# A change to a kernel

A Trainium2 kernel in raw Bass. Each change is traced through the code before it is run; then its result is given, and at the end why.

## The inputs

From the reference program:

~~~python
kernel_name = 'mk_recurrent_d2_jaxref_r8_6fe09d'
~~~

The reference program's inputs, by name, type and shape:

~~~text
L0_attn_x: float32 [2, 512, 256]
L0_attn_norm_scale: float32 [256]
L0_attn_in_proj_w: float32 [256, 1284]
L0_attn_conv_weight: float32 [4, 512]
L0_attn_conv_bias: float32 [512]
L0_attn_A_log: float32 [4]
L0_attn_dt_bias: float32 [4]
L0_attn_D: float32 [512]
L0_attn_out_proj_w: float32 [512, 256]
L0_ffn_gate_w: float32 [8, 256]
L0_ffn_fc1_w: float32 [8, 704, 256]
L0_ffn_fc2_w: float32 [8, 704, 256]
L0_ffn_proj_w: float32 [8, 256, 704]
L1_attn_Wq: float32 [2048, 256]
L1_attn_Wk: float32 [512, 256]
L1_attn_Wv: float32 [512, 256]
L1_attn_Wo: float32 [256, 2048]
L1_ffn_gamma: float32 [256]
L1_ffn_beta: float32 [256]
L1_ffn_weight: float32 [256, 256]
L1_ffn_bias: float32 [256]
L1_ffn_alpha: float32 [256]
~~~

## The kernel

This version passes the check below. Parts that the changes do not touch are left out, as marked.

~~~python
import concourse.bass as bass
from concourse import mybir
from contextlib import ExitStack
F32 = mybir.dt.float32
F32R = mybir.dt.float32r
BF16 = mybir.dt.bfloat16
U32 = mybir.dt.uint32
I32 = mybir.dt.int32
P = 128
BATCH, SEQ, C = 2, 512, 256
T = BATCH * SEQ
NT = T // P
TB = SEQ // P
KC = C // P
HALF = SEQ
DI, NH = 512, 4
NCH = DI // P
PROJ = 2 * DI + NH + 2 * P
DT0 = 2 * DI
B0, C0 = DT0 + NH, DT0 + NH + P
TAPS = 4
E, I = 8, 704
FULL = I // P
TAIL = I - FULL * P
NTAIL = E * TAIL // P
WM = 3 * C
FC2, PJ = C, 2 * C
H, KVH, HD = 32, 8, 64
GQ = H // KVH
GW = GQ * HD + 2 * HD
NR = GQ + 1
PAIRS = BATCH * GQ // 2
NCOL = P * TB * (TB + 1) // 2
PARAMS = {}
# ... lines 35 to 39 left out
NPARAM = _at
NCONST = 3 * P + E
NCOMB = E + NTAIL
NJ = 2 * T // P + E - 1
SLOTS = NJ * P
HC = FULL + 1
MASKED = -1e30
PROJS = [("ssm", m) for m in range(NCH)] + [("B", 0), ("C", 0)] + [("gate", m) for m in range(NCH)]
POFF = [P * j * (j + 1) // 2 for j in range(TB)]
SCORES = [[(0, 3, 0)], [(0, 2, 0), (0, 0, 3 * P)], [(0, 1, 0), (1, 1, 2 * P)], [(1, 3, 0)], [(1, 2, 0), (1, 0, 3 * P)]]
MASKS = [(3 * P, 3 * P), (2 * P, 2 * P), (P, 0), (3 * P, 3 * P), (2 * P, 2 * P)]
HEADS_AT = (3, 5)
TURNED = [[(0, 0, 0)], [(0, 1, 0), (0, 3, 3 * P)], [(1, 0, 0)], [(1, 1, 0), (1, 3, 3 * P)], [(0, 2, 0), (1, 2, 2 * P)]]
STEPS = 5 * PAIRS
LAG = 6
TO_V = 2
def schedule(kind):
    own = [(14, 0, "VO", 0, 0), (1, 8, "Kh", 1, 0), (2, 6, "Kl", 1, 0)]
    for r in range(PAIRS):
        for k in range(5):
            n = 5 * r + k
            own += [(n, 2, "S", r, k), (n, 4, "E", r, k), (n + LAG, 3, "T", r, k), (n + LAG + TO_V, 5, "A", r, k)]
        for h in range(2):
            own += [(5 * r + HEADS_AT[h], 5, "N", r, h)]
        own += [(5 * r + 4 + LAG + TO_V + 1, 1, "O", r, 0)]
    for b in range(BATCH):
        if kind != "first":
            own += [(10 * b + 2, 8, "Vh", b, 0), (10 * b + 3, 8, "Vl", b, 0)]
        for m in range(KC):
            own += [(10 * b + 9 + LAG + TO_V + 3 + m, 8.5, "W", b * KC + m, 0)]
    def half(i, n, slow):
        z = [(n, 8, "Q", i, 0), (n + 1, 8, "Q", i, 1), (n + 1, 8, "r", i, 0), (n + 2, 8, "r", i, 1), (n + 3, 6, "a", i, 0),
             (n + 4, 6, "a", i, 1), (n + 5, 8, "h", i, 0)]
        return z + [(n + 6, 6, "l", i, 0), (n + 6 + slow, 6, "l", i, 1)]
    ready = [(11, 8, "Kh", 2, 0), (12, 6, "Kl", 2, 0)]
    if kind == "first":
        ready += [(0, 7, "KW", 0, 0), (3, 0, "VQ", 0, 0)] + half(1, 0, 1) + half(2, 7, 0) + half(3, 13, 0)
        for b in range(BATCH):
            n = 3 + 7 * b
            for k in range(2):
                ready += [(n + k, 8.2, "Kq", b, k), (n + k + 1, 8.2, "Kr", b, k), (n + k + 4, 6.2, "Ka", b, k)]
        ready += [(1 + t, 8.95, "F", t, 0) for t in range(NT)]
        for k in range(KC * BATCH):
            ready += [(16 + k // 2, 8.4, "G", k, 0)]
    else:
        ready += [(0, 1, "VQ", 0, 0)] + half(2, 3, 0) + half(3, 13, 0)
    ends = [(4 + 2 * n, 8.6, "Z", n, 0) for n in range(KC * BATCH)]
    lists = {"first": [(own, False), (ready, False)], "middle": [(own, True), (own, False), (ready, False)],
             "last": [(own, True), (own, False)], "tail": [(own, True), (ends, False)]}[kind]
    picked = [(n - late * STEPS, p, late, op, i, k) for at, late in lists for n, p, op, i, k in at if (n >= STEPS) == late]
    return [z[2:] for z in sorted(picked, key=lambda z: z[:2])]
Q_MOVES = 4 * 16 * GQ
def q_moved(b, groups):
    return groups * Q_MOVES - (Q_MOVES // 2 if b == 0 else 0)
K_MOVES = 4 * 16
def layered_kernel(nc, x, params, consts, select, rope, w_in, w_out, w_moe, w_moe_tail, w_qkv, w_o, w_sign, out):
    ALU = mybir.AluOpType
    ACT = mybir.ActivationFunctionType
    AX = mybir.AxisListType
    ctx = ExitStack()
    with ctx:
        def sem(name):
            return ctx.enter_context(nc.semaphore(name))
        def sb(name, shape, dt=F32, scope=ctx):
            return scope.enter_context(nc.sbuf_tensor(name, shape, dt))
        bank = [ctx.enter_context(nc.psum_tensor(f"bank{i}", [P, HALF], F32)) for i in range(8)]
        cst = sb("cst", [P, NCONST])
        ident, upto, after = cst[:, 0:P], cst[:, P:2 * P], cst[:, 2 * P:3 * P]
# ... lines 108 to 126 left out
        def col(name, i=0):
            return par[:, PARAMS[name][0] + i:PARAMS[name][0] + i + 1]
        def cols(name):
            return par[:, PARAMS[name][0]:PARAMS[name][0] + PARAMS[name][1]]
# ... lines 131 to 168 left out
        BT = sb("BT", [P, T], F32, s1)
        CT = sb("CT", [P, T], F32, s1)
# ... lines 171 to 232 left out
        v_all = sb("v_all", [P, NT, KVH * HD], F32, s3)
        v_exp = sb("v_exp", [P, NT, HD], F32, s3)
        v_hi = sb("v_hi", [P, NT, 3 * HD], F32R, s3)
# ... lines 236 to 243 left out
        def k_mix(r, b):
            if r == 0:
                return prob[:, b, :, :].rearrange("p h n -> p (h n)")[:, 0:4 * HALF].rearrange("p (i j n) -> p i j n", i=2, j=2)
            return v_all[:, b * TB:(b + 1) * TB, :].rearrange("p (i j) n -> p i j n", i=2)
        s3.close()
        x_sorted = nc.dram_tensor("x_sorted", (SLOTS, C), F32, kind="Internal").ap()
        slot_row = nc.dram_tensor("slot_row", (SLOTS, 2), U32, kind="Internal").ap()
        y_rows = nc.dram_tensor("y_rows", (2 * T + SLOTS, C), F32, kind="Internal").ap()
        k_rows = nc.dram_tensor("k_rows", (KVH, HD // 2, 2, T), F32, kind="Internal").ap()
        v_rows = nc.dram_tensor("v_rows", (T, KVH * HD), F32, kind="Internal").ap()
        def sems(names):
            return (sem(n) for n in names.split())
# ... lines 256 to 287 left out
        v_full, v_copied, kx_full, kx_roped, kadd_done, k_in, khi_done, klo_done, vhi_done, vlo_done = sems(
            "v_full v_copied kx_full kx_roped kadd_done k_in khi_done klo_done vhi_done vlo_done")
# ... lines 290 to 301 left out
        def end_phase(eng):
            k = ends[eng.engine] = ends.get(eng.engine, 0) + 1
            eng.drain().then_inc(phase_done, 1)
            eng.wait_ge(phase_done, 5 * k)
        def stepper(eng, signal):
            n = [0]
            def then(ins):
                n[0] += 1
                ins.then_inc(signal, 1)
                eng.wait_ge(signal, n[0])
            return then
        vec = nc.vector
        TT, TS, STT = vec.tensor_tensor, vec.tensor_scalar, vec.scalar_tensor_tensor
# ... lines 315 to 317 left out
        def carried(c):
            return c - c // TB
        @block.sync
        def _(sp):
# ... lines 322 to 328 left out
            def load_wk(r, c, s, to):
                at = GQ * HD + s * HD // 2
                sp.dma_start(to.rearrange("p (g d) -> p g d", g=GQ),
                             w_qkv[r * GQ:(r + 1) * GQ, :, c, at:at + HD // 2].rearrange("g p d -> p g d")).then_inc(kv_in, 16)
# ... lines 333 to 351 left out
            def expert_rows(j):
                s = j % 3
                e = sp.value_load(owner[0:1, j:j + 1], min_val=0, max_val=E - 1)
                if j > 2:
                    sp.wait_ge(hid_full, 3 * j - 6)
                sp.dma_start(wm[:, s, :, 0:PJ], wv[bass.ds(e, 1), :, :, 0:PJ].rearrange("a i p n -> p (a i) n")).then_inc(expert_in[s], 16)
                for f in range(2):
                    sp.dma_start(wtl[:, s, :, f * TAIL:(f + 1) * TAIL],
                                 tails[bass.ds(e // 2, 1), bass.ds(e % 2, 1), :, 2 * f:2 * f + 2, :].rearrange(
                                     "a b p k q -> (a b p) k q")).then_inc(expert_in[s], 16)
            def expert_back(j):
                s = j % 3
                e = sp.value_load(owner[0:1, j:j + 1], min_val=0, max_val=E - 1)
                if j > 2:
                    sp.wait_ge(row_full, j - 2)
                sp.dma_start(wm[:, s, :, PJ:WM], wv[bass.ds(e, 1), :, :, PJ:WM].rearrange("a i p n -> p (a i) n")).then_inc(back_in[s], 16)
                sp.dma_start(ptl[TAIL:P, s, :], tail_rows[bass.ds(e // 2, 1), bass.ds(e % 2, 1), :, PJ:WM].rearrange(
                    "a b q n -> (a b q) n")).then_inc(back_in[s], 16)
# ... lines 370 to 376 left out
            sp.dma_start(xg[:, 4:NJ, :], xr[:, 4:NJ, :]).then_inc(xg_in[2], 16)
            with nc.allow_non_contiguous_dma(reason="one index and one weight per row"):
                sp.dma_start(to_row[:, :, :], slot_row.rearrange("(j p) a -> p j a", p=P)).then_inc(to_row_in, 16)
            expert_rows(2)
# ... lines 381 to 396 left out
            def move_q(g, b):
                hh = g * 2 + b
                for src, done in ((q_hi, qhi_done), (q_lo, qlo_done)):
                    at = 0 if src is q_hi else 2
                    sp.wait_ge(done, hh + 1 if at == 0 else hh * 2 + 2)
                    if at == 0 and g > 0:
                        sp.wait_ge(score_full, g * STEPS + (b * 10 + 10 - STEPS))
                    for i in range(2):
                        for h in range(2 if hh == 0 else 0, GQ):
                            sp.dma_start(qT[(at + i) * 32:(at + i + 1) * 32, b, h, :].bitcast(F32),
                                         src[h * 32:(h + 1) * 32, i, :].bitcast(F32)).then_inc(q_in[b], 16)
            def store_k(r, b):
                to = k_rows.rearrange("(r g) d i t -> r (g d) i t", r=2)[r, :, :, b * HALF:(b + 1) * HALF]
                sp.wait_ge(kadd_done, 4 * r + 2 * b + 2)
                sp.dma_start(to, k_mix(r, b)[:, :, 0, :]).then_inc(k_out[2 if r else b], 16)
            def spread_k(g, b):
                hh = g * 2 + b
                if hh > 0:
                    sp.wait_ge(klo_done, hh)
                for p in range(4):
                    src = k_rows[g, :, p % 2, b * HALF:(b + 1) * HALF] if g else k_mix(0, b)[0:32, p % 2, 0, :]
                    sp.dma_start(k_exp[p * 32:(p + 1) * 32, :], src).then_inc(k_in, 16)
            def load_v(g, b):
                sp.wait_ge(vlo_done, g * 2 + (b - 1))
                src = v_rows.rearrange("(t p) (g d) -> g p t d", p=P, d=HD)
                sp.dma_start(v_exp[:, b * TB:(b + 1) * TB, :], src[g, :, b * TB:(b + 1) * TB, :]).then_inc(v_in[b], 16)
            def load_wq(g):
                if g > 0:
                    sp.wait_ge(wqlo_done, g)
                for c in range(KC):
                    src = w_qkv[g, :, c, 0:GQ * HD]
                    for s in range(2):
                        sp.dma_start(wq_raw[:, c, s * P:(s + 1) * P].rearrange("p (h d) -> p h d", h=GQ),
                                     src.rearrange("p (h s d) -> p s h d", s=2, d=HD // 2)[:, s, :, :]).then_inc(wq_in, 16)
            def load_wo(g):
                if g > 0:
                    sp.wait_ge(wolo_done, g)
                sp.dma_start(wo_raw[:, :, :], w_o[g, :, :, :]).then_inc(wo_in, 16)
            load_wq(0)
            load_wo(0)
            for c in range(KC):
                for s in range(2):
                    load_wk(1, c, s, wk_raw[:, c, s * P:(s + 1) * P])
            def store_v(b):
                sp.wait_ge(v_copied, (b + 1) * TB)
                sp.dma_start(v_rows.rearrange("(t p) n -> p t n", p=P)[:, b * TB:(b + 1) * TB, :],
                             v_all[:, b * TB:(b + 1) * TB, :]).then_inc(v_out[b], 16)
            sp.wait_ge(kadd_done, 2)
            spread_k(0, 0)
            store_k(0, 0)
            move_q(0, 0)
            store_v(0)
            store_k(0, 1)
            spread_k(0, 1)
            store_v(1)
            load_wq(1)
            for b in range(BATCH):
                sp.wait_ge(v_out[b], 16)
            sp.wait_ge(k_out[0], 16)
            sp.wait_ge(k_out[1], 16)
            spread_k(1, 0)
            load_v(1, 0)
            load_wq(2)
            move_q(0, 1)
            store_k(1, 0)
            move_q(1, 0)
            store_k(1, 1)
            spread_k(1, 1)
            load_v(1, 1)
            load_wo(1)
            def group(g, more):
                move_q(g, 1)
                spread_k(g + 1, 0)
                load_v(g + 1, 0)
                if more:
                    load_wq(g + 2)
                move_q(g + 1, 0)
                spread_k(g + 1, 1)
                load_v(g + 1, 1)
                load_wo(g + 1)
# ... lines 477 to 480 left out
            for b in range(BATCH):
                sp.wait_ge(x_ready, NT // 2 + (b + 1) * TB // 2)
                ts = slice(b * TB, (b + 1) * TB)
                sp.dma_start(out.rearrange("(t p) c -> p t c", p=P)[:, ts, :], x_tok[:, ts, :]).then_inc(out_done, 16)
            sp.wait_ge(out_done, BATCH * 16)
        @block.vector
        def _(dve):
            then = stepper(dve, vstep)
            def norm_stats(src, ready=None):
                for t in range(NT):
                    if ready:
                        ready(t)
                    vec.bn_stats(stats[:, t, :], src[:, t, :]).then_inc(stat_ready, 1)
                norm_spread()
            def norm_spread():
                dve.wait_ge(stat_ready, NT * norms[0] + NT)
                for t in range(NT):
                    ins = vec.bn_aggr(mv[:, t, :], stats[:, t, :])
                    ins.then_inc(aggr_ready, 1)
                dve.wait_ge(aggr_ready, NT * norms[0] + NT)
                norms[0] += 1
            norms = [0]
            roots = [0]
            def rsqrt_asked(src, eps):
                TS(root_arg, src, eps, None, ALU.add).then_inc(var_ready, 1)
            def rsqrt_made(dst, ready=None):
                roots[0] += 1
                dve.wait_ge(root_ready, roots[0])
                then(vec.reciprocal(dst, root))
                then(TT(sv[:, 3, :], root_arg, dst, ALU.mult))
                then(TT(sv[:, 3, :], sv[:, 3, :], dst, ALU.mult))
                then(TS(sv[:, 3, :], sv[:, 3, :], -0.5, 1.5, ALU.mult, ALU.add))
                if ready:
                    TT(dst, dst, sv[:, 3, :], ALU.mult).then_inc(ready, 1)
                else:
                    then(TT(dst, dst, sv[:, 3, :], ALU.mult))
            def rsqrt(dst, src, eps):
                rsqrt_asked(src, eps)
                rsqrt_made(dst)
# ... lines 520 to 529 left out
            then(TT(sv[:, 7, :], rstd, rrms, ALU.mult))
            for src, scale, ready in ((h_tok, sv[:, 7, :], h_ready), (xn_tok, rstd, xn_ready)):
                for t in range(NT):
                    TS(src[:, t, :], x_tok[:, t, :], mv[:, t, 0:1], scale[:, t:t + 1], ALU.subtract, ALU.mult).then_inc(ready, 1)
            for k in range(KC * BATCH):
                b, c = k // KC, k % KC
                cs = slice(b * HALF, (b + 1) * HALF)
                dve.wait_ge(hi_done, k + 1)
                TT(hT_lo[:, c, cs], hT[:, c, cs], hT_hi[:, c, cs].bitcast(F32), ALU.subtract).then_inc(lo_done, 1)
# ... lines 539 to 605 left out
            def weigh_experts():
                dve.wait_ge(e2_ready, 1)
                then(TS(pr[:, 2, :], pr[:, 1, :], 1.0, None, ALU.add))
                dve.wait_ge(pool_ready, 5)
                vec.reciprocal(row_to[:, 0, :, 1].bitcast(F32), pr[:, 2, :]).then_inc(pr_ready, 1)
                dve.wait_ge(pr_ready, 1)
                TT(row_to[:, 1, :, 1].bitcast(F32), pr[:, 1, :], row_to[:, 0, :, 1].bitcast(F32), ALU.mult).then_inc(pr_ready, 1)
# ... lines 613 to 628 left out
            def lower_y(c):
                ts = slice(c * P, (c + 1) * P)
                dve.wait_ge(y_hi_done, c + 1)
                TT(y_lo[:, c % 3, :, :], gate[:, :, ts], y_hi[:, c % 3, :, :].bitcast(F32), ALU.subtract).then_inc(y_lo_done, 1)
            def residual(n):
                dve.wait_ge(s_full, n + 1)
                TT(s_tok[:, 2 * n:2 * n + 2, :], bank[6 + n % 2][:, :].rearrange("p (t c) -> p t c", c=C),
                   xn_tok[:, 2 * n:2 * n + 2, :], ALU.add).then_inc(s_part, 1)
# ... lines 637 to 650 left out
            def scan_back(c):
# ... lines 652 to 662 left out
                then(TT(dx[:, c % 2, :, :], yv, dx[:, c % 2, :, :], ALU.add))
                TT(gate[:, :, ts], dx[:, c % 2, :, :], gate[:, :, ts], ALU.mult).then_inc(y_ready, 1)
            for c in range(NT + 1):
                if c < NT:
# ... lines 667 to 680 left out
            def rows(j):
                dve.wait_ge(row_full, j + 1)
                if j > 1:
                    dve.wait_ge(row_out[j % 2], j // 2 * 16)
                TS(y_row[:, j % 2, :], bank[6][:, 0:C], to_row[:, j, 1:2].bitcast(F32), None, ALU.mult).then_inc(row_taken, 1)
            def centre_signs():
                dve.wait_ge(l1_in, 32)
                for i, (s, at) in enumerate(((0, 0), (1, 0), (1, HD // 2))):
                    vec.tensor_copy(rp4[:, i, :, :, :], rp[:, :, s, at:at + HD // 2].unsqueeze(2).to_broadcast(
                        [P, TB, 4, HD // 2])).then_inc(rp4_ready, 1)
                then(vec.reduce_sum(wst[:, :, 0:1], wsg, axis=AX.X))
                then(TS(wst[:, :, 1:2], wst[:, :, 0:1], 1.0 / C, None, ALU.mult))
                for m in range(KC):
                    TS(wcen[:, m, :], wsg[:, m, :], wst[:, m, 1:2], None, ALU.subtract).then_inc(wcen_ready, 1)
                TT(ab[:, :], cols("alpha"), cols("bias"), ALU.mult).then_inc(ab_ready, 1)
# ... lines 696 to 712 left out
            def mixed_pair(n):
                dve.wait_ge(pair_in[n], 32)
                ts = slice(2 * n, 2 * n + 2)
                TT(gate_y[:, ts, :], gy[:, 0, ts, :], gy[:, 1, ts, :], ALU.add).then_inc(mixed, 1)
            def add_pair(n):
                xt2, g2 = x_tok[:, 2 * n:2 * n + 2, :], gate_y[:, 2 * n:2 * n + 2, :]
                dve.wait_ge(gated, n + 1)
                then(TT(g2, g2, s_tok[:, 2 * n:2 * n + 2, :], ALU.mult))
                TT(xt2, xt2, g2, ALU.add).then_inc(x_ready, 1)
            def pair_stats(n):
                dve.wait_ge(x_ready, n + 1)
                for t in (2 * n, 2 * n + 1):
                    vec.bn_stats(stats[:, t, :], x_tok[:, t, :]).then_inc(stat_ready, 1)
# ... lines 726 to 742 left out
            def lower_norm(k):
                b, c = k // KC, k % KC
                cs = slice(b * HALF, (b + 1) * HALF)
                dve.wait_ge(hi_done, KC * BATCH + k + 1)
                TT(xnT_lo[:, c, cs], bank[k][:, :], xnT_hi[:, c, cs].bitcast(F32), ALU.subtract).then_inc(lo_done, 1)
            def rope_part(mix, x, k):
                TT(mix[:, 0, k, :], x, turns[:, k, :], ALU.mult)
                return TT(mix[:, 1, 1 - k, :], x, turns[:, 2 * (1 - k), :], ALU.mult)
            def rope_k(r, b, k, bk):
                dve.wait_ge(kx_full, 4 * r + 2 * b + k + 1)
                rope_part(k_mix(r, b), bk[:, :], k).then_inc(kx_roped, 1)
            def lower_v(g, b):
                ts = slice(b * TB, (b + 1) * TB)
                dve.wait_ge(vhi_done, g * 2 + (b + 1))
                src = v_all[:, ts, 0:HD] if g == 0 else v_exp[:, ts, :]
                TT(v_lo[:, ts, HD:2 * HD], src, v_hi[:, ts, HD:2 * HD].bitcast(F32), ALU.subtract).then_inc(vlo_done, 1)
            def rope_q(hh, k):
                dve.wait_ge(x_full[k], hh + 1)
                if not (isinstance(hh, int) and hh == 0):
                    dve.wait_ge(qlo_done, hh * 2)
                rope_part(q_mix, bank[6 + k][:, :], k).then_inc(x_roped[k], 1)
            def attend(now, steps):
                for late, op, i, k in steps:
                    g = now - 1 if late else now
                    q = g * PAIRS + i
                    u = q * 5 + k
                    if op == "S":
                        bk = bank[(i + k) % 2]
                        dve.wait_ge(score_full, u + 1)
                        segs = SCORES[k]
                        if k == 2:
                            vec.tensor_reduce(out=nmax[:, i % 2, :, 1:2], in_=bk[:, :].rearrange("p (h n) -> p h n", h=2),
                                              op=ALU.max, axis=AX.X, negate=True).then_inc(max_ready, 1)
                        else:
                            for h, j, at in segs:
                                ins = vec.tensor_reduce(out=nmax[:, i % 2, h, j:j + 1], in_=bk[:, at:at + (j + 1) * P],
                                                        op=ALU.max, axis=AX.X, negate=True)
                            ins.then_inc(max_ready, 1)
                    elif op == "N":
                        dve.wait_ge(exp_done, q * 5 + (HEADS_AT[k] + 2))
                        vec.reciprocal(rinv[:, i % 2, k, :], rsum[:, i % 2, k, :]).then_inc(rinv_ready, 1)
                    elif op == "T":
                        b_ = (i + k) % 4
                        dve.wait_ge(phi_done, u + 1)
                        TT(p_lo[:, b_, :], bank[2 + b_ % 2][:, :], p_hi[:, b_, :].bitcast(F32), ALU.subtract).then_inc(plo_done, 1)
                    elif op == "O":
                        b, m = i // 2, i % 2
                        dve.wait_ge(ohi_done, q + 1)
                        TT(o_lo[:, b, m, :], bank[4 + m][:, :], o_hi[:, b, m, :].bitcast(F32), ALU.subtract).then_inc(olo_done, 1)
                    elif op == "W":
                        b, m = i // KC, i % KC
                        cs = slice(b * HALF, (b + 1) * HALF)
                        dve.wait_ge(wo_full, g * (BATCH * KC) + (i + 2))
                        if g == 0:
                            vec.tensor_copy(sT[:, m, cs], bank[6 + m][:, :]).then_inc(w_added[m], 1)
                        else:
                            TT(sT[:, m, cs], sT[:, m, cs], bank[6 + m][:, :], ALU.add).then_inc(w_added[m], 1)
                    elif op == "r":
                        rope_q(now * 2 + i, k)
                    elif op == "Vl":
                        lower_v(now, i)
                    elif op == "Kr":
                        if k == 0:
                            dve.wait_ge(v_out[i], 16)
                        rope_k(1, i, k, bank[6 + k])
# ... lines 808 to 814 left out
                rope_q(0, k)
            dve.wait_ge(x_roped[1], 1)
            TT(q_mix[:, :, 0, :], q_mix[:, :, 0, :], q_mix[:, :, 1, :], ALU.add).then_inc(qadd_done, 2)
            lower_norm(2)
            dve.wait_ge(qhi_done, 1)
            for i in range(2):
                for h in range(2):
                    hs = slice(h * 32, (h + 1) * 32)
                    ins = TT(qT[(2 + i) * 32:(3 + i) * 32, 0, h, :], q_mix[hs, i, 0, :], q_hi[hs, i, :].bitcast(F32), ALU.subtract)
            ins.then_inc(q_first, 1)
            lower_norm(3)
            TT(q_lo[:, :, :], q_mix[:, :, 0, :], q_hi[:, :, :].bitcast(F32), ALU.subtract).then_inc(qlo_done, 2)
            for k in range(2):
                rope_k(0, 1, k, bank[4 + k])
            rsqrt_made(rrms, second_ready)
            for b in range(BATCH):
                lower_v(0, b)
            attend(0, schedule("first"))
            for gp in range(KVH // 2 - 1):
                for a in range(2):
                    attend(gp * 2 + (1 + a), schedule("middle"))
            attend(KVH - 1, schedule("last"))
            attend(KVH, schedule("tail"))
            for m in range(KC):
                dve.wait_ge(w_added[m], KVH * BATCH)
            for n in range(KC * BATCH):
                s, m = n // KC, n % KC
                cs = slice(s * HALF, (s + 1) * HALF)
                dve.wait_ge(g1_ready, KC * BATCH)
                TT(sT[:, m, cs], sT[:, m, cs], g1T[:, m, cs], ALU.mult).then_inc(sg_ready, 1)
            for n in range(NT // 2):
                dve.wait_ge(back_full, n + 1)
# ... lines 847 to 849 left out
        def _(act):
            actv = nc.scalar.activation
            def root(n):
                act.wait_ge(var_ready, n + 1)
                actv(sv[:, 2, :], sv[:, 0, :], ACT.Sqrt).then_inc(root_ready, 1)
# ... lines 855 to 860 left out
            for k in range(2 * KC * BATCH):
                b, c = k // KC % BATCH, k % KC
                cs = slice(b * HALF, (b + 1) * HALF)
                act.wait_ge(tr_full, k + 1)
                if k < KC * BATCH:
# ... lines 866 to 877 left out
            for b in range(BATCH):
                cs = slice(b * HALF, (b + 1) * HALF)
                for kind, m in PROJS:
                    bk = bank[2 + n % 6]
# ... lines 882 to 896 left out
            def upper_y(c):
                ts = slice(c * P, (c + 1) * P)
                act.wait_ge(y_ready, c + 1)
                if c > 2:
                    act.wait_ge(s_full, (c - 3) // 2 + 1)
                actv(y_hi[:, c % 3, :, :], gate[:, :, ts], ACT.Copy).then_inc(y_hi_done, 1)
            act.wait_ge(diff_ready, 1)
            actv(pr[:, 1, :], pr[:, 0, :], ACT.Exp).then_inc(e2_ready, 1)
# ... lines 905 to 925 left out
            def turned_x(j):
                act.wait_ge(xg_full, j + 1)
                if j > 1:
                    act.wait_ge(hid_full, 3 * j - 3)
                actv(xgT[:, j % 2, :, :], bank[7][:, 0:KC * P].rearrange("p (k n) -> p k n", k=KC), ACT.Copy).then_inc(xgT_ready, 1)
# ... lines 931 to 966 left out
            end_phase(act)
            def split_wq(g):
                act.wait_ge(wq_in, g * 64 + 64)
                if not (isinstance(g, int) and g == 0):
                    act.wait_ge(x_full[1], g * 2)
                actv(wq_hi[:, :, :], wq_raw[:, :, :], ACT.Copy).then_inc(wqhi_done, 1)
            def copy_v(t):
                act.wait_ge(v_full, t + 1)
                actv(v_all[:, t, :], bank[t // TB * 2 + t % 2][:, :], ACT.Copy).then_inc(v_copied, 1)
            def upper_q(now, i):
                hh = now * 2 + i
                act.wait_ge(qadd_done, hh * 2 + 2)
                if i > 0:
                    act.wait_ge(q_in[(i - 1) % 2], q_moved((i - 1) % 2, now + (i + 1) // 2))
                actv(q_hi[:, :, :], q_mix[:, :, 0, :], ACT.Copy).then_inc(qhi_done, 1)
            def upper_k(now, i):
                hh = now * 2 + i
                act.wait_ge(k_in, hh * K_MOVES + K_MOVES)
                if not (isinstance(now, int) and now * STEPS + i * 10 - 10 <= 0):
                    act.wait_ge(score_full, now * STEPS + (i * 10 - 10))
                actv(kT[:, i % 2, 0, :], k_exp[:, :], ACT.Copy).then_inc(khi_done, 1)
            def attend(now, steps):
                for late, op, i, k in steps:
                    g = now - 1 if late else now
                    q = g * PAIRS + i
                    u = q * 5 + k
                    if op == "E":
                        bk = bank[(i + k) % 2]
                        act.wait_ge(max_ready, u + 1)
                        if k == 0 and (not isinstance(g, int) or q > 1):
                            act.wait_ge(pt_full, q * 5 - 5)
                        if k == 0 and isinstance(g, int) and q < 2:
                            act.wait_ge(k_out[q], 16)
                        for h, j, at in SCORES[k]:
                            ins = actv(prob[:, i % 2, h, POFF[j]:POFF[j] + (j + 1) * P], bk[:, at:at + (j + 1) * P], ACT.Exp,
                                       bias=nmax[:, i % 2, h, j:j + 1], accum_out=rsum[:, i % 2, h, j:j + 1])
                        ins.then_inc(exp_done, 1)
                    elif op == "T":
                        b_ = (i + k) % 4
                        act.wait_ge(pt_full, u + 1)
                        act.wait_ge(av_done, u + 1)
                        actv(p_hi[:, b_, :], bank[2 + b_ % 2][:, :], ACT.Copy).then_inc(phi_done, 1)
                    elif op == "O":
                        b, m = i // 2, i % 2
                        act.wait_ge(av_done, q * 5 + 9)
                        if m == 0 and not (isinstance(g, int) and b * KC + g * (BATCH * KC) <= 1):
                            act.wait_ge(wo_full, g * (BATCH * KC) + (b * KC - 1))
                        actv(o_hi[:, b, m, :], bank[4 + m][:, :], ACT.Copy).then_inc(ohi_done, 1)
                    elif op == "VO":
                        act.wait_ge(wo_in, g * 16 + 16)
                        act.wait_ge(wo_full, g * (BATCH * KC) + 1)
                        actv(wo_hi[:, :, :], wo_raw[:, :, :], ACT.Copy).then_inc(wohi_done, 1)
                    elif op == "VQ":
                        split_wq(now + 1)
                    elif op == "KW":
                        act.wait_ge(kv_in, 160)
                        actv(wk_raw[:, :, :], wk_raw[:, :, :], ACT.Copy, scale=HD ** -0.5).then_inc(k_scaled, 1)
                        act.wait_ge(k_scaled, 2)
                        actv(wk_hi[:, :, :], wk_raw[:, :, :], ACT.Copy).then_inc(w_hi_done, 1)
                    elif op == "h":
                        upper_q(now, i)
                    elif op == "Kh":
                        upper_k(now, i)
                    elif op == "Vh":
                        ts = slice(i * TB, (i + 1) * TB)
                        act.wait_ge(v_in[i], now * 16)
                        act.wait_ge(av_done, now * STEPS + (10 * i - 6))
                        actv(v_hi[:, ts, HD:2 * HD], v_exp[:, ts, :], ACT.Copy).then_inc(vhi_done, 1)
                    elif op == "F":
                        act.wait_ge(second_ready, 1)
                        actv(xn2[:, i, :], xn1[:, i, :], ACT.Copy, scale=sv[:, 5, i:i + 1]).then_inc(h_ready, 1)
                    elif op == "G":
                        b, c = i // KC, i % KC
                        act.wait_ge(tr_full, 3 * KC * BATCH + i + 1)
                        actv(signT[:, c, b * HALF:(b + 1) * HALF], bank[6 + i % 2][:, :], ACT.Sign, scale=col("gamma", c),
                             bias=col("beta", c)).then_inc(sign_ready, 1)
                    elif op == "Z":
                        m, s = i // 2, i % 2
                        act.wait_ge(sign_full, i + 1)
                        actv(g1T[:, m, s * HALF:(s + 1) * HALF], bank[i % 2][:, :], ACT.Silu,
                             scale=col("alpha", m), bias=ab[:, m:m + 1]).then_inc(g1_ready, 1)
            root(2)
            split_wq(0)
            for k in range(KC * BATCH):
                b, c = k // KC, k % KC
                act.wait_ge(tr_full, 2 * KC * BATCH + k + 1)
                actv(xnT_hi[:, c, b * HALF:(b + 1) * HALF], bank[k][:, :], ACT.Copy).then_inc(hi_done, 1)
            root(3)
            actv(sv[:, 8, :], ones[:, 0:NT], ACT.Exp)
            copy_v(0)
            copy_v(1)
            upper_q(0, 0)
            for i in range(2):
                for h in range(2):
                    hs = slice(h * 32, (h + 1) * 32)
                    ins = actv(qT[i * 32:(i + 1) * 32, 0, h, :], q_mix[hs, i, 0, :], ACT.Copy)
            ins.then_inc(q_first, 1)
            upper_k(0, 0)
            for t in range(2, NT):
                copy_v(t)
            act.wait_ge(vpad_ready, 4)
            for b in range(BATCH):
                ts = slice(b * TB, (b + 1) * TB)
                act.wait_ge(v_copied, (b + 1) * TB)
                actv(v_hi[:, ts, HD:2 * HD], v_all[:, ts, 0:HD], ACT.Copy).then_inc(vhi_done, 1)
            act.sem_inc(exp_done, 2)
            act.wait_ge(ab_ready, 1)
            attend(0, schedule("first"))
            for gp in range(KVH // 2 - 1):
                for a in range(2):
                    attend(gp * 2 + (1 + a), schedule("middle"))
            attend(KVH - 1, schedule("last"))
            attend(KVH, schedule("tail"))
        @block.gpsimd
        def _(gp_):
            GT = pool.tensor_tensor
            pool.memset(zeros[:, :], 0.0).then_inc(pool_ready, 1)
            pool.iota(tile_no[:, :], [[1, NJ]], base=0, channel_multiplier=0).then_inc(pool_ready, 1)
            pool.iota(row_to[:, :, :, 0], [[T, 2], [P, NT]], base=0, channel_multiplier=1).then_inc(pool_ready, 1)
            pool.memset(spare_to[:, :, 1].bitcast(F32), 0.0).then_inc(pool_ready, 1)
# ... lines 1087 to 1091 left out
            def first_tap(b):
                for m in range(NCH):
                    gp_.wait_ge(ssm_in, b * NCH + m + 1)
                    pool.tensor_scalar(xs[:, m, b * HALF:(b + 1) * HALF], ssm[:, m, TAPS - 1:TAPS - 1 + SEQ],
                                       col("conv_w", m * TAPS + TAPS - 1), col("conv_b", m), ALU.mult, ALU.add).then_inc(conv_start, 1)
# ... lines 1097 to 1099 left out
            def decay(c):
                if c > 1:
                    gp_.wait_ge(decay_full, c - 1)
                GT(decay_in[:, c % 2, :, :], upto.unsqueeze(1).to_broadcast([P, NH, P]),
                   dts[:, 7, c, :].unsqueeze(2).to_broadcast([P, NH, P]), ALU.mult).then_inc(decay_ready, 1)
            def send(t):
                for k in range(2):
                    to = bass.IndirectOffsetOnAxis(ap=slot_u[:, 2 * t + k:2 * t + k + 1], axis=0)
                    pool.indirect_dma_start(out=x_sorted, out_offset=to, in_=xn_tok[:, t, :], in_offset=None).then_inc(sent, 16)
                    pool.indirect_dma_start(out=slot_row, out_offset=to, in_=row_to[:, k, t, :], in_offset=None).then_inc(sent, 16)
            decay(0)
            for c in range(NT):
                ts = slice(c * P, (c + 1) * P)
                if c + 1 < NT:
                    decay(c + 1)
# ... lines 1115 to 1127 left out
                if c % TB:
                    GT(c_dec[:, c % 2, :, :], since[:, c % 2, :, :], CT[:, ts].unsqueeze(1).to_broadcast([P, NH, P]),
                       ALU.mult).then_inc(cdec_ready, 1)
            end_phase(gp_)
# ... lines 1132 to 1139 left out
            end_phase(gp_)
            for v in (v_hi, v_lo):
                for z in (0, 2):
                    pool.memset(v[:, :, z * HD:(z + 1) * HD].bitcast(F32), 0.0).then_inc(vpad_ready, 1)
            def split_wq(g):
                gp_.wait_ge(wqhi_done, g + 1)
                GT(wq_lo[:, :, :], wq_raw[:, :, :], wq_hi[:, :, :].bitcast(F32), ALU.subtract).then_inc(wqlo_done, 1)
            def lower_k(hh, b):
                gp_.wait_ge(khi_done, hh + 1)
                GT(kT[:, b, 1, :], k_exp[:, :], kT[:, b, 0, :].bitcast(F32), ALU.subtract).then_inc(klo_done, 1)
            def add_k(r, b, k):
                mix = k_mix(r, b)
                gp_.wait_ge(kx_roped, 4 * r + 2 * b + 2)
                GT(mix[:, k, 0, :], mix[:, k, 0, :], mix[:, k, 1, :], ALU.add).then_inc(kadd_done, 1)
            def attend(now, steps):
                for late, op, i, k in steps:
                    g = now - 1 if late else now
                    q = g * PAIRS + i
                    hh = now * 2 + i
                    if op == "N":
                        gp_.wait_ge(rinv_ready, q * 2 + (k + 1))
                        for j in range(TB):
                            seg = prob[:, i % 2, k, POFF[j]:POFF[j] + (j + 1) * P]
                            ins = GT(seg, seg, rinv[:, i % 2, k, j:j + 1].to_broadcast([P, (j + 1) * P]), ALU.mult)
                        ins.then_inc(prob_ready, 1)
                    elif op == "VO":
                        gp_.wait_ge(wohi_done, g + 1)
                        GT(wo_lo[:, :, :], wo_raw[:, :, :], wo_hi[:, :, :].bitcast(F32), ALU.subtract).then_inc(wolo_done, 1)
                    elif op == "VQ":
                        split_wq(now + 1)
                    elif op == "a":
                        gp_.wait_ge(x_roped[1], hh + 1)
                        GT(q_mix[:, k, 0, :], q_mix[:, k, 0, :], q_mix[:, k, 1, :], ALU.add).then_inc(qadd_done, 1)
                    elif op == "l":
                        gp_.wait_ge(qhi_done, hh + 1)
                        GT(q_lo[:, k, :], q_mix[:, k, 0, :], q_hi[:, k, :].bitcast(F32), ALU.subtract).then_inc(qlo_done, 1)
                    elif op == "Kl":
                        lower_k(hh, i % 2)
                    elif op == "KW":
                        gp_.wait_ge(w_hi_done, 4)
                        GT(wk_lo[:, :, :], wk_raw[:, :, :], wk_hi[:, :, :].bitcast(F32), ALU.subtract).then_inc(w_lo_done, 1)
                    elif op == "Ka":
                        add_k(1, i, k)
# ... lines 1183 to 1195 left out
        def _(pe):
            def tr(dst, src):
                return nc.tensor.transpose(dst, src, ident)
            def split3(dst, w_h, w_l, m_h, m_l, start, stop):
                mm(dst, w_l, m_h, start=start, stop=False)
                mm(dst, w_h, m_l, start=False, stop=False)
                return mm(dst, w_h, m_h, start=False, stop=stop)
            pe.wait_ge(cst_in, 16)
            for k in range(2 * KC * BATCH):
                b, c = k // KC % BATCH, k % KC
                src, ready = (h_tok, h_ready) if k < KC * BATCH else (xn_tok, xn_ready)
                pe.wait_ge(ready, (b + 1) * TB)
                for t in range(TB):
                    ins = tr(bank[k][:, t * P:(t + 1) * P], src[:, b * TB + t, c * P:(c + 1) * P])
# ... lines 1210 to 1246 left out
            def out_rows(t):
                if t == 0:
                    pe.wait_ge(w_lo_done, 2)
                if t > 3 and t % 2 == 0:
                    pe.wait_ge(s_part, t // 2 - 1)
                pe.wait_ge(y_lo_done, t + 1)
                for k in range(NCH):
                    ins = split3(bank[6 + t // 2 % 2][:, t % 2 * C:(t % 2 + 1) * C], y_hi[:, t % 3, k, :], y_lo[:, t % 3, k, :],
                                 w_out_hi[:, k, :], w_out_lo[:, k, :], k == 0, k == NCH - 1)
                if t % 2:
                    ins.then_inc(s_full, 1)
# ... lines 1258 to 1266 left out
            def scan_front(c):
# ... lines 1268 to 1276 left out
                if c:
                    pe.wait_ge(cbm_ready, c)
                mm(bank[2][:, 0:P], BT[:, ts], CT[:, ts], start=True, stop=True).then_inc(cb_full, 1)
                pe.wait_ge(xs_ready, (c // TB + 1) * NCH)
                if c:
# ... lines 1282 to 1312 left out
            def turn_x(j):
                pe.wait_ge(xg_in[min((j + 3) // 4, 2)] if j < 4 else xg_in[2], 16)
                if j > 0:
                    pe.wait_ge(xgT_ready, j)
                for c in range(KC):
                    ins = tr(bank[7][:, c * P:(c + 1) * P], xg[:, j, c * P:(c + 1) * P])
                ins.then_inc(xg_full, 1)
# ... lines 1320 to 1326 left out
                def part(dst, w):
                    for c in range(KC):
                        ins = mm(dst, w(c), xgT[:, u, c, :], start=c == 0, stop=c == KC - 1)
                    return ins
# ... lines 1331 to 1339 left out
            def project(j):
                s, u = j % 3, j % 2
                pe.wait_ge(back_in[s], 32 * (j // 3 + 1))
                pe.wait_ge(hE_done, 2 * j + 2)
                if j > 0:
                    pe.wait_ge(row_taken, j)
                for i in range(HC):
                    ins = mm(bank[6][:, 0:C], hE[:, u, i * P:(i + 1) * P], wm[:, s, i, PJ:WM] if i < FULL else ptl[:, s, :],
                             start=i == 0, stop=i == HC - 1)
                ins.then_inc(row_full, 1)
# ... lines 1350 to 1370 left out
            end_phase(pe)
            def turn_norm(k, ready, bk):
                b, c = k // KC, k % KC
                pe.wait_ge(ready, (NT if ready is h_ready else NT) + (b + 1) * TB)
                for t in range(TB):
                    ins = tr(bk[:, t * P:(t + 1) * P], xn1[:, b * TB + t, c * P:(c + 1) * P])
                ins.then_inc(tr_full, 1)
            def on_rows(dst, w_h, w_l, b):
                cs = slice(b * HALF, (b + 1) * HALF)
                for c in range(KC):
                    ins = split3(dst, w_h(c), w_l(c), xnT_hi[:, c, cs], xnT_lo[:, c, cs], c == 0, c == KC - 1)
                return ins
            def make_q(hh, b, k):
                on_rows(bank[6 + k][:, :], lambda c: wq_hi[:, c, k * P:(k + 1) * P], lambda c: wq_lo[:, c, k * P:(k + 1) * P], b).then_inc(x_full[k], 1)
            def make_k(r, b, k, bk):
                w_h, w_l = (wk_hi, wk_lo) if r else (kv_hi[:, 0, :, :], kv_lo[:, 0, :, :])
                on_rows(bk[:, :], lambda c: w_h[:, c, k * P:(k + 1) * P], lambda c: w_l[:, c, k * P:(k + 1) * P], b).then_inc(kx_full, 1)
            def make_v(t):
                if t % TB > 1:
                    pe.wait_ge(v_copied, t - 1)
                ts = slice(t * P, (t + 1) * P)
                for c in range(KC):
                    ins = split3(bank[t // TB * 2 + t % 2][:, :], xnT_hi[:, c, ts], xnT_lo[:, c, ts], kv_hi[:, 1, c, :], kv_lo[:, 1, c, :],
                                 c == 0, c == KC - 1)
                ins.then_inc(v_full, 1)
            def attend(now, steps, held):
                for late, op, i, k in steps:
                    g = now - 1 if late else now
                    q = g * PAIRS + i
                    u = q * 5 + k
# ... lines 1401 to 1404 left out
                    if op == "S":
                        if k == 0 and q == 0:
                            pe.wait_ge(q_first, 2)
                        elif k == 0 and (i % 2 == 0 or q == 1):
                            pe.wait_ge(q_in[b], q_moved(b, now + 1))
                        if k == 0 and i % 2 == 0:
                            pe.wait_ge(klo_done, now * 2 + (b + 1))
                        pe.wait_ge(exp_done, u + 1)
                        for h, j, at in SCORES[k]:
                            n = (j + 1) * P
                            dst = bank[(i + k) % 2][:, at:at + n]
                            qs = qT[:, b, 2 * (i % 2) + h, j * P:(j + 1) * P]
                            mm(dst, qs, kT[:, b, 0, 0:n], start=(h, j, at) == SCORES[k][0], stop=False)
                            mm(dst, qs, kT[:, b, 1, 0:n], start=False, stop=False)
                        lo, moved = MASKS[k]
                        mm(bank[(i + k) % 2][:, lo:HALF], mask_b[:, :], id_b[:, moved:moved + HALF - lo], start=False,
                           stop=True).then_inc(score_full, 1)
                    elif op == "T":
                        if k in (0, 2):
                            pe.wait_ge(prob_ready, q * 2 + (1 if k == 0 else 2))
                        pe.wait_ge(plo_done, u + 1)
                        for h, j, at in TURNED[k]:
                            for r in range(j, TB):
                                ins = tr(bank[2 + (i + k) % 2][:, at + (r - j) * P:at + (r - j + 1) * P],
                                         prob[:, i % 2, h, POFF[r] + j * P:POFF[r] + (j + 1) * P])
                        ins.then_inc(pt_full, 1)
                    elif op == "A":
                        pe.wait_ge(plo_done, u + 3)
                        if k == 0:
                            pe.wait_ge(olo_done, q + 1)
                            if i % 2 == 0:
                                pe.wait_ge(vlo_done, g * 2 + (b + 1))
                        b_ = (i + k) % 4
                        for h, j, at in TURNED[k]:
                            n = (TB - j) * P
                            dst = bank[4 + i % 2][:, j * P:j * P + n]
                            vs = slice(HD, 3 * HD) if h == 0 else slice(0, 2 * HD)
                            last = k == 4 and h == 1
                            ins = split3(dst, v_hi[:, b * TB + j, vs], v_lo[:, b * TB + j, vs], p_hi[:, b_, at:at + n],
                                         p_lo[:, b_, at:at + n], k == 0, last)
                        ins.then_inc(av_done, 1)
# ... lines 1446 to 1455 left out
                    elif op == "Q":
                        hh = now * 2 + i
                        if k == 0 and i % 2 == 0:
                            pe.wait_ge(wqlo_done, now + (i // 2 + 1))
                        make_q(hh, i % 2, k)
                        held[k] = (x_roped[k], hh + 1)
# ... lines 1462 to 1475 left out
                        ins.then_inc(sign_full, 1)
            for k in range(KC * BATCH):
                turn_norm(k, xn_ready, bank[k])
            pe.wait_ge(lo_done, KC * BATCH + 2)
            for k in range(2):
                make_k(0, 0, k, bank[4 + k])
            pe.wait_ge(wqlo_done, 1)
            for k in range(2):
                make_q(0, 0, k)
            for t in range(TB):
                make_v(t)
            pe.wait_ge(lo_done, 2 * KC * BATCH)
            pe.wait_ge(kx_roped, 2)
            for k in range(2):
                make_k(0, 1, k, bank[4 + k])
            for t in range(TB, NT):
                make_v(t)
            pe.sem_inc(plo_done, 2)
            pe.sem_inc(olo_done, 2)
            pe.sem_inc(av_done, 4)
            pe.sem_inc(wo_full, 1)
            pe.wait_ge(mask_ready, 2)
            pe.wait_ge(v_copied, NT)
            pe.wait_ge(kx_roped, 4)
            attend(0, schedule("first"), [(x_roped[k], 1) for k in range(2)])
            pe.wait_ge(sign_ready, KC * BATCH)
            for gp in range(KVH // 2 - 1):
                for a in range(2):
                    now = gp * 2 + (1 + a)
                    attend(now, schedule("middle"), [(x_roped[k], now * 2 + 2) for k in range(2)])
            attend(KVH - 1, schedule("last"), [(x_roped[k], KVH * 2) for k in range(2)])
            pe.wait_ge(exp_done, KVH * STEPS + 2)
            pe.wait_ge(turns_ready, 2)
            attend(KVH, schedule("tail"), [(w_added[m], (KVH - 1) * BATCH) for m in range(KC)])
            for n in range(NT // 2):
                pe.wait_ge(sg_ready, KC * (n // (TB // 2) + 1))
                for j in range(2 * KC):
                    t, m = 2 * n + j // KC, j % KC
# ... lines 1514 to 1520 left out
    after = p[:, None] > p[None, :]
# ... lines 1522 to 1535 left out
def kernel(**inputs):
# ... lines 1537 to 1540 left out
    def by_column(v):
        return v.reshape(-1, P).T
    def rows(v):
        return np.broadcast_to(v, (P, v.shape[0]))
# ... lines 1545 to 1554 left out
    def chunks(f, n):
        return f.reshape(n, P, KC, P).transpose(0, 3, 2, 1).reshape(n, P, C)
    cut = FULL * P
# ... lines 1558 to 1572 left out
    args = [nc.dram_tensor(k, v.shape, mybir.dt.from_np(v.dtype), kind="ExternalInput").ap() for k, v in sent.items()]
    args.append(nc.dram_tensor("out_x", (T, C), F32, kind="ExternalOutput").ap())
# ... lines 1575 to 1578 left out
~~~

## The check

Each version is built for the chip and then run in the instruction-level simulator with its race detector on. The run must end, and the outputs must be finite and agree with the reference within bounds. A version can fail by a data race, a semaphore race, a deadlock, NaN or inf, wrong values, a read of memory that it has not written, or a refusal by the build. The simulator fills memory that was never written with NaN and refuses most reads of bytes that still belong to an earlier tile. The race detector takes semaphore waits and drains, with what follows from them, as order. Queue order serves between TensorE's matmuls and transposes, except in the row-tile case below; on another engine it does not order a compute instruction's write after an earlier compute instruction's read, whatever the distance. It also counts as data races, when nothing orders them, two engines on one PSUM bank and 32-partition quadrant, reads included; two matmuls from different row tiles of one tiling mode into one bank and quadrant; and two Pool instructions in which different Q7 cores both read or both write the same 16 partitions, the cores being counted from each operand's start partition. A wait on an engine's compute instruction covers its earlier compute instructions. Most reads of SBUF or PSUM bytes last written under another tensor's name are refused, padding included.

## Change 1, to the kernel above

~~~diff
--- before.py
+++ after.py
@@ -79,6 +79,7 @@
             for k in range(2):
                 ready += [(n + k, 8.2, "Kq", b, k), (n + k + 1, 8.2, "Kr", b, k), (n + k + 4, 6.2, "Ka", b, k)]
         ready += [(1 + t, 8.95, "F", t, 0) for t in range(NT)]
+        ready += [(t - TB, 8.3, "Vp", t, 0) for t in range(TB, NT)] + [(4, 8.5, "Vh", 1, 0), (5, 8.5, "Vl", 1, 0)]
         for k in range(KC * BATCH):
             ready += [(16 + k // 2, 8.4, "G", k, 0)]
     else:
@@ -827,8 +828,7 @@
             for k in range(2):
                 rope_k(0, 1, k, bank[4 + k])
             rsqrt_made(rrms, second_ready)
-            for b in range(BATCH):
-                lower_v(0, b)
+            lower_v(0, 0)
             attend(0, schedule("first"))
             for gp in range(KVH // 2 - 1):
                 for a in range(2):
@@ -979,6 +979,10 @@
                 if i > 0:
                     act.wait_ge(q_in[(i - 1) % 2], q_moved((i - 1) % 2, now + (i + 1) // 2))
                 actv(q_hi[:, :, :], q_mix[:, :, 0, :], ACT.Copy).then_inc(qhi_done, 1)
+            def first_v(b):
+                ts = slice(b * TB, (b + 1) * TB)
+                act.wait_ge(v_copied, (b + 1) * TB)
+                actv(v_hi[:, ts, HD:2 * HD], v_all[:, ts, 0:HD], ACT.Copy).then_inc(vhi_done, 1)
             def upper_k(now, i):
                 hh = now * 2 + i
                 act.wait_ge(k_in, hh * K_MOVES + K_MOVES)
@@ -1027,6 +1031,10 @@
                         upper_q(now, i)
                     elif op == "Kh":
                         upper_k(now, i)
+                    elif op == "Vp":
+                        copy_v(i)
+                    elif op == "Vh" and now == 0:
+                        first_v(i)
                     elif op == "Vh":
                         ts = slice(i * TB, (i + 1) * TB)
                         act.wait_ge(v_in[i], now * 16)
@@ -1062,13 +1070,10 @@
                     ins = actv(qT[i * 32:(i + 1) * 32, 0, h, :], q_mix[hs, i, 0, :], ACT.Copy)
             ins.then_inc(q_first, 1)
             upper_k(0, 0)
-            for t in range(2, NT):
+            for t in range(2, TB):
                 copy_v(t)
             act.wait_ge(vpad_ready, 4)
-            for b in range(BATCH):
-                ts = slice(b * TB, (b + 1) * TB)
-                act.wait_ge(v_copied, (b + 1) * TB)
-                actv(v_hi[:, ts, HD:2 * HD], v_all[:, ts, 0:HD], ACT.Copy).then_inc(vhi_done, 1)
+            first_v(0)
             act.sem_inc(exp_done, 2)
             act.wait_ge(ab_ready, 1)
             attend(0, schedule("first"))
@@ -1419,7 +1424,11 @@
                         lo, moved = MASKS[k]
                         mm(bank[(i + k) % 2][:, lo:HALF], mask_b[:, :], id_b[:, moved:moved + HALF - lo], start=False,
                            stop=True).then_inc(score_full, 1)
+                    elif op == "Vp":
+                        make_v(i)
                     elif op == "T":
+                        if q < 2 and k == 0:
+                            pe.wait_ge(v_copied, NT)
                         if k in (0, 2):
                             pe.wait_ge(prob_ready, q * 2 + (1 if k == 0 else 2))
                         pe.wait_ge(plo_done, u + 1)
@@ -1488,14 +1497,12 @@
             pe.wait_ge(kx_roped, 2)
             for k in range(2):
                 make_k(0, 1, k, bank[4 + k])
-            for t in range(TB, NT):
-                make_v(t)
             pe.sem_inc(plo_done, 2)
             pe.sem_inc(olo_done, 2)
             pe.sem_inc(av_done, 4)
             pe.sem_inc(wo_full, 1)
             pe.wait_ge(mask_ready, 2)
-            pe.wait_ge(v_copied, NT)
+            pe.wait_ge(v_copied, TB)
             pe.wait_ge(kx_roped, 4)
             attend(0, schedule("first"), [(x_roped[k], 1) for k in range(2)])
             pe.wait_ge(sign_ready, KC * BATCH)
~~~

### Trace

1. Hunks in order.
- `schedule("first")`: adds `Vp` for t=4..7 at positions 0..3 with priority 8.3, `Vh` for half 1 at (4, 8.5) and `Vl` for half 1 at (5, 8.5).
- Vector queue: `lower_v(0, 1)` leaves the prologue, and `lower_v(0, 0)` stays.
- Scalar queue: adds `first_v(b)`, which reads `v_all`, writes `v_hi` and touches `v_copied` and `vhi_done`.
- Scalar `attend`: `Vp` calls `copy_v(i)` (banks 2 and 3 into `v_all`); `Vh` at now == 0 calls `first_v(i)`.
- Scalar prologue: its copy loop now covers only t=2..3, and it runs only `first_v(0)`.
- Tensor `attend`: `Vp` calls `make_v(i)`; the first `T` of pairs 0 and 1 waits for `v_copied` 8.
- Tensor prologue: `make_v` for t=4..7 is removed, and the wait on `v_copied` drops from 8 to 4.

2. Sizes: TB = 4, NT = 8, PAIRS = 2·4//2 = 4, STEPS = 20. `picked` is sorted by `(n - late*STEPS, p)`. For "first", both lists have late = False, so the key is (n, p). Vector, Scalar, Pool and Tensor each walk this one list and act only on their own ops.

3. Do the banks of the moved projections clash? `bank[t // TB * 2 + t % 2]` gives t=4 bank 2, t=5 bank 3, t=6 bank 2, t=7 bank 3. The earlier contents of banks 2 and 3 are the transposes of `turn_norm(2)` and `turn_norm(3)`, which Scalar and Vector read. The retained `pe.wait_ge(lo_done, 2 * KC * BATCH)` waits for 8, which covers Vector's `lower_norm(3)`. That in turn had waited on `hi_done` for the Scalar read. `S` writes `bank[(i + k) % 2]`, banks 0 and 1 only. Their v tiles t=0..3 are copied before `pe.wait_ge(v_copied, TB)` passes.

4. Are banks 2 and 3 reused within the new stretch safely? `make_v(6)` has 6 % 4 = 2 > 1 and waits for `v_copied` 5, so tile 4 has been copied out of bank 2. `make_v(7)` waits for 6, so tile 5 has left bank 3. The first `T` is at position 6 and writes bank 2; the next, at position 7, writes bank 3. The added `pe.wait_ge(v_copied, NT)` at q=0, k=0 precedes both. This ordering is closed by that line.

5. Who writes `v_hi` and `v_lo` for half 1? `first_v(1)` waits for `v_copied` 8, then increments `vhi_done` to 2. `lower_v(0, 1)` waits for 2 and increments `vlo_done` to 2. `A` at i=2, k=0 waits for `vlo_done` 0·2+(1+1) = 2. The zero padding was awaited by `act.wait_ge(vpad_ready, 4)` before `first_v(0)`. The names and dtypes match the old loop. These accesses are covered if the queues get that far.

6. Who depends on `v_copied` reaching 8? Besides Tensor's first `T`, the sync queue does: `store_v(1)` has `sp.wait_ge(v_copied, (b + 1) * TB)`, which is 8. The sync order is printed without gaps: `spread_k(0, 0)`, `store_k(0, 0)`, `move_q(0, 0)`, `store_v(0)`, `store_k(0, 1)`, `spread_k(0, 1)`, `store_v(1)`, `load_wq(1)`. So nothing after `store_v(1)` is issued until the copy of tile 7 completes. Until now, all eight copies ran before Scalar's `attend(0, ...)`, so this wait could not depend on anything inside `attend`.

7. Scalar's list by hand for the first positions:
- Position 0: `E`(0,0) at 4, `KW` at 7, `Vp` 4 at 8.3.
- Position 1: `E`(0,1), `Kh` 1 at 8, `Vp` 5 at 8.3.
- Position 2: `E`(0,2), `Vp` 6 at 8.3.
- Position 3: `VQ` at priority 0, `E`(0,3) at 4, then `Vp` 7 at 8.3.
- Position 4: `E`(0,4), then `Vh` 1 at 8.5.

The `VQ` entry comes from `ready += [(0, 7, "KW", 0, 0), (3, 0, "VQ", 0, 0)]`. It stands ahead of `Vp` 7 at the same position, 0 against 8.3.

8. Does the earlier part get through? `Kh` 1 waits for `k_in` 1·64 + 64 = 128. That needs `spread_k(0, 1)`, which sits before `store_v(1)` and waits for `klo_done` 1. Its preceding `store_v(0)` needs only `v_copied` 4, met in the prologue. `KW` waits on `kv_in` 160. The loads `load_wk(1, ...)` are issued before the sync waits; the others lie in lines left out, where this change touches nothing. No printed wait before position 3 needs tile 7.

9. What does `VQ` wait for? On Scalar it calls `split_wq(now + 1)` with now = 0, so g = 1: `act.wait_ge(wq_in, g * 64 + 64)`, which is 128. Each `load_wq` issues KC·2 = 4 DMAs of 16, so 64. `load_wq(0)` supplies the first 64, and the second 64 comes from `load_wq(1)`. That call stands after `store_v(1)` on the sync queue. It also waits for `wqlo_done` 1, which Pool supplies from `split_wq(0)` and is not involved.

10. Closing the loop: Scalar at `VQ` waits for `wq_in` 128. Sync must issue `load_wq(1)` for that, but is held in `store_v(1)` on `v_copied` 8. With `Vp` 4, 5 and 6 done, `v_copied` is 7, since the prologue gave 4. The eighth increment is `copy_v(7)`, which is behind `VQ` on the same Scalar queue. `copy_v` on Scalar is the only printed incrementer of `v_copied`. The Trainium skill's PSUM page says the Scalar queue is strict FIFO, and the wait is placed on that engine's stream, so `copy_v(7)` cannot pass it. The cycle is closed.

11. Could another load meet the `wq_in` wait? `load_wq(2)` and later calls follow `load_wq(1)` on the sync queue. The left-out sync lines stand before the definition of `load_wq`. The passing wait `g * 64 + 64` matches exactly one `load_wq` per group. Nothing printed gives an extra 64.

12. Effects on the others: Tensor issues `make_v(7)`, since it needs only 6 copies, and later stops at or before the first `T`, which wants 8. Vector's `Kr` waits for `v_out[0]`, which can be met, but `Kr` of half 1 needs `v_out[1]`, which is never sent. Everything behind stalls.

13. Weighing: the bank reuse and the half-1 split of v are ordered by steps 3 to 5, and no race or stale read appears before the stall. The cycle Scalar `VQ` → sync `load_wq(1)` behind `store_v(1)` → Scalar `copy_v(7)` does not depend on timing, because both orders are queue orders. The forecast is a hang in the first attention group.

Verdict before the run: it deadlocks (chance of passing: 3 in 100).

### Result

The version deadlocked.

~~~text
DeadlockException: Deadlock detected!
simulate(): machine quiescent with 45 timeline(s) still parked — deadlock:
  core 0 I-1618: parked on SemWait { wait: SyncWait { sync_type: semaphore, id: 216, ant_name: Some("v_copied"), wait_mode: sem_ge_imm, wait_value: Some(8), wait_reg: None }, receive_overhead_ns: 0 }
  core 0 I-2893: parked on SemWait { wait: SyncWait { sync_type: semaphore, id: 243, ant_name: Some("score_full"), wait_mode: sem_ge_imm, wait_value: Some(6), wait_reg: None }, receive_overhead_ns: 7 }
  core 0 I-4519: parked on SemWait { wait: SyncWait { sync_type: semaphore, id: 108, ant_name: Some("wq_in"), wait_mode: sem_ge_imm, wait_value: Some(128), wait_reg: None }, receive_overhead_ns: 4 }
[cut]
~~~

## Trying a fix

Step 10 found it: the park on `v_copied` 8 is Sync's `store_v(1)`, and the one on `wq_in` 128 is Scalar's `split_wq(1)`, queued at position 3 ahead of `copy_v(7)`. Tile 7 must be copied before `VQ`; placing its `Vp` at position 2 supplies that.

~~~diff
--- before.py
+++ after.py
@@ -80,5 +80,5 @@
                 ready += [(n + k, 8.2, "Kq", b, k), (n + k + 1, 8.2, "Kr", b, k), (n + k + 4, 6.2, "Ka", b, k)]
         ready += [(1 + t, 8.95, "F", t, 0) for t in range(NT)]
-        ready += [(t - TB, 8.3, "Vp", t, 0) for t in range(TB, NT)] + [(4, 8.5, "Vh", 1, 0), (5, 8.5, "Vl", 1, 0)]
+        ready += [(min(t - TB, 2), 8.3, "Vp", t, 0) for t in range(TB, NT)] + [(4, 8.5, "Vh", 1, 0), (5, 8.5, "Vl", 1, 0)]
         for k in range(KC * BATCH):
             ready += [(16 + k // 2, 8.4, "G", k, 0)]
~~~

Tiles 6 and 7 now share position 2, in that order. `make_v(7)` waits for `v_copied` 6, supplied at Scalar's position 1, and `copy_v(7)` precedes `VQ`, so `store_v(1)` and `load_wq(1)` can proceed. The first `T` still waits for 8, and `Kr` of half 1 comes after `Vl`. The remaining risk is that left-out buffers or waits relied on all projections being finished before the attention group; nothing printed shows this. Chance of passing: 85 in 100.

The patched version passed the check.

The pass confirms that copying tile 7 before `VQ` removes the hang; the patched version was not run on a chip. The patch cures the fault and gives up only the separate position of `Vp` 7. "Tile 7 must be copied before `VQ`" holds only while Sync keeps `store_v(1)` ahead of `load_wq(1)`. The forecast's remaining risk was a guess about left-out lines, and the check found no such fault.

## Why change 1 failed

Two in-order queues may not each hold, behind a wait, what the other's wait needs. The rule comes from the queue order and the code's semaphore waits. Before the change all eight copies ran ahead of Scalar's `attend(0, ...)`, which protected Sync's order.

The `score_full` 6 wait follows: `exp_done` stops at 2 + 3 = 5, and the sixth `S` needs 6.

A chip would hang too (not run). The code's waits close the cycle, and the Trainium skill's page on debugging hangs lists an unsatisfiable set of semaphore waits as a cause.

The trace in hindsight. The trace's forecast was right. Steps 7, 9 and 10 decided it: the sort order, the count that `VQ` needs, and the copy queued behind it. The message names no engine, so giving its waits to Scalar and Sync rests on the code.

Step 11 is false where it says "The left-out sync lines stand before the definition of `load_wq`". One gap, "lines 477 to 480 left out", stands after `group`. The conclusion survives, since those lines come behind `store_v(1)` on the same queue.

Step 9's "Pool supplies from `split_wq(0)`" rests on a left-out call: on gpsimd only the definition and the `VQ` use are printed. Step 8 rested partly on left-out lines for `kv_in`.

Step 7's list is incomplete: it omits the Scalar `F` entries, which stand last (8.95) at positions 1 to 4 among those it covers. `F` 0 and `F` 1 run before `VQ`, but they wait only for `second_ready` 1, which Vector gives before its `attend`, so the conclusion is unchanged.

The patched version supports the ordering in steps 3 to 5: it keeps those waits, moves only `Vp` 7 to position 2, and raised no race.

To carry over. When work is moved from a prologue into a scheduled loop, take each semaphore it increments, find the other queues that wait on it, and check whether anything behind those waits is needed by an entry sorted ahead of the moved work.
